# Second layer's self-loop scores and first layer's bias add moved to GpSimd and VectorE in the node phase

A Trainium2 kernel in raw Bass, reviewed for correctness before it was run.

## The reference

~~~python
import numpy as np
import jax
import jax.numpy as jnp
def _softmax(x, axis=-1):
    return jax.nn.softmax(x, axis=axis)
def _gelu(x):
    return jax.nn.gelu(x, approximate=True)
def _silu(x):
    return jax.nn.silu(x)
def _sigmoid(x):
    return jax.nn.sigmoid(x)
def _layernorm(x, axis=-1, eps=1e-05):
    m = jnp.mean(x, axis=axis, keepdims=True)
    v = jnp.var(x, axis=axis, keepdims=True)
    return (x - m) / jnp.sqrt(v + eps)
def _scatter_add(tgt, idx, src, axis=0):
    return tgt.at[idx].add(src)
def _segment_sum(src, seg, n):
    return jax.ops.segment_sum(src, seg, n)
kernel_name = 'mk_gnn_resnorm_d2_gnn_r16_177302'
def setup_inputs(seed: int=0):
    np.random.seed(seed)
    _w = jnp.asarray
    def _rec_inputs():
        import jax
        import jax.numpy as jnp
        _gk = jax.random.key(seed)
        x = -0.0001126 + 1 * jax.random.normal(jax.random.fold_in(_gk, 1), (6250, 256), jnp.float32)
        src = jax.random.randint(jax.random.fold_in(_gk, 2), (100000,), 0, 6250, jnp.int32)
        dst = jax.random.randint(jax.random.fold_in(_gk, 3), (100000,), 0, 6250, jnp.int32)
        _o = jnp.argsort(dst, stable=True)
        src = src[_o]
        dst = dst[_o]
        return (x, src, dst)
    x, src, dst = _rec_inputs()
    def _L0_gnn_setup():
        import jax, jax.numpy as jnp
        import numpy as np
        H, C = (4, 64)
        NEG_SLOPE = 0.2
        def _gatv2_layer(x, src, dst, n, Wl, Wr, att, b):
            xl = (x @ Wl).reshape(n, H, C)
            xr = (x @ Wr).reshape(n, H, C)
            e = jax.nn.leaky_relu(xl[src] + xr[dst], NEG_SLOPE)
            logits = jnp.einsum('ehc,hc->eh', e, att)
            m = jax.ops.segment_max(logits, dst, num_segments=n)
            ex = jnp.exp(logits - m[dst])
            denom = jax.ops.segment_sum(ex, dst, num_segments=n)
            alpha = ex / (denom[dst] + 1e-16)
            msg = xl[src] * alpha[:, :, None]
            out = jax.ops.segment_sum(msg, dst, num_segments=n)
            return out.reshape(n, H * C) + b
        key = jax.random.key(seed)
        ks = jax.random.split(key, 10)
        N, E, F = (1875, 30000, 256)
        x = jax.random.normal(ks[0], (N, F), dtype=jnp.float32)
        edge_index = jax.random.randint(ks[1], (2, E), 0, N, dtype=jnp.int64)
        s = 1.0 / np.sqrt(F)
        def w(k, shape):
            return jax.random.uniform(k, shape, jnp.float32, -s, s)
        return {'x': x, 'edge_index': edge_index, 'Wl1': w(ks[2], (F, H * C)), 'Wr1': w(ks[3], (F, H * C)), 'att1': w(ks[4], (H, C)), 'b1': jnp.zeros((H * C,), jnp.float32), 'Wl2': w(ks[5], (F, H * C)), 'Wr2': w(ks[6], (F, H * C)), 'att2': w(ks[7], (H, C)), 'b2': jnp.zeros((H * C,), jnp.float32)}
    _L0_gnn_all = _L0_gnn_setup()
    _L0_gnn_in = {k: v for k, v in _L0_gnn_all.items() if k in ('Wl1', 'Wr1', 'att1', 'b1', 'Wl2', 'Wr2', 'att2', 'b2')}
    del _L0_gnn_all
    def _L1_gnn_setup():
        import jax, jax.numpy as jnp
        import numpy as np
        ALPHA = 0.2
        N_NODES, N_EDGES, N_FEAT, N_HID, N_HEADS = (3125, 50000, 256, 32, 8)
        key = jax.random.key(seed)
        k_h, k_w, k_a, k_s, k_d = jax.random.split(key, 5)
        h = jax.random.normal(k_h, (N_NODES, N_FEAT), dtype=jnp.float32)
        W = jax.random.normal(k_w, (N_HEADS, N_FEAT, N_HID), dtype=jnp.float32) * 0.05
        a = jax.random.normal(k_a, (N_HEADS, 2 * N_HID), dtype=jnp.float32) * 0.05
        src = jax.random.randint(k_s, (N_EDGES,), 0, N_NODES, dtype=jnp.int32)
        dst = jax.random.randint(k_d, (N_EDGES,), 0, N_NODES, dtype=jnp.int32)
        return {'h': h, 'W': W, 'a': a, 'src': src, 'dst': dst}
    _L1_gnn_all = _L1_gnn_setup()
    _L1_gnn_in = {k: v for k, v in _L1_gnn_all.items() if k in ('W', 'a')}
    del _L1_gnn_all
    return {'x': x, 'src': src, 'dst': dst, 'L0_gnn_Wl1': _L0_gnn_in['Wl1'], 'L0_gnn_Wr1': _L0_gnn_in['Wr1'], 'L0_gnn_att1': _L0_gnn_in['att1'], 'L0_gnn_b1': _L0_gnn_in['b1'], 'L0_gnn_Wl2': _L0_gnn_in['Wl2'], 'L0_gnn_Wr2': _L0_gnn_in['Wr2'], 'L0_gnn_att2': _L0_gnn_in['att2'], 'L0_gnn_b2': _L0_gnn_in['b2'], 'L1_gnn_W': _L1_gnn_in['W'], 'L1_gnn_a': _L1_gnn_in['a']}
def reference(x, src, dst, L0_gnn_Wl1, L0_gnn_Wr1, L0_gnn_att1, L0_gnn_b1, L0_gnn_Wl2, L0_gnn_Wr2, L0_gnn_att2, L0_gnn_b2, L1_gnn_W, L1_gnn_a):
    import jax
    import jax.numpy as jnp
    def _L0_gnn_ref(x, edge_index, Wl1, Wr1, att1, b1, Wl2, Wr2, att2, b2):
        import jax, jax.numpy as jnp
        import numpy as np
        H, C = (4, 64)
        NEG_SLOPE = 0.2
        def _gatv2_layer(x, src, dst, n, Wl, Wr, att, b):
            xl = (x @ Wl).reshape(n, H, C)
            xr = (x @ Wr).reshape(n, H, C)
            e = jax.nn.leaky_relu(xl[src] + xr[dst], NEG_SLOPE)
            logits = jnp.einsum('ehc,hc->eh', e, att)
            m = jax.ops.segment_max(logits, dst, num_segments=n)
            ex = jnp.exp(logits - m[dst])
            denom = jax.ops.segment_sum(ex, dst, num_segments=n)
            alpha = ex / (denom[dst] + 1e-16)
            msg = xl[src] * alpha[:, :, None]
            out = jax.ops.segment_sum(msg, dst, num_segments=n)
            return out.reshape(n, H * C) + b
        n = x.shape[0]
        loops = jnp.arange(n, dtype=edge_index.dtype)
        src = jnp.concatenate([edge_index[0], loops])
        dst = jnp.concatenate([edge_index[1], loops])
        h = _gatv2_layer(x, src, dst, n, Wl1, Wr1, att1, b1)
        h = jax.nn.elu(h)
        h = _gatv2_layer(h, src, dst, n, Wl2, Wr2, att2, b2)
        return h
    def _L1_gnn_ref(h, W, a, src, dst):
        import jax, jax.numpy as jnp
        import numpy as np
        ALPHA = 0.2
        N_NODES, N_EDGES, N_FEAT, N_HID, N_HEADS = (3125, 50000, 256, 32, 8)
        N = h.shape[0]
        H, _, D = W.shape
        Wh = jnp.einsum('nf,hfd->hnd', h, W)
        a1, a2 = (a[:, :D], a[:, D:])
        s1 = jnp.einsum('hnd,hd->hn', Wh, a1)
        s2 = jnp.einsum('hnd,hd->hn', Wh, a2)
        e = jax.nn.leaky_relu(s1[:, src] + s2[:, dst], ALPHA)
        seg_max = jax.vmap(lambda x: jax.ops.segment_max(x, dst, num_segments=N))(e)
        ex = jnp.exp(e - seg_max[:, dst])
        denom = jax.vmap(lambda x: jax.ops.segment_sum(x, dst, num_segments=N))(ex)
        attn = ex / denom[:, dst]
        msg = attn[:, :, None] * Wh[:, src]
        out = jax.vmap(lambda m: jax.ops.segment_sum(m, dst, num_segments=N))(msg)
        return jnp.transpose(out, (1, 0, 2)).reshape(N, H * D)
    edge_index = jnp.stack([src, dst])
    x = _layernorm(x + _L0_gnn_ref(x, edge_index, L0_gnn_Wl1, L0_gnn_Wr1, L0_gnn_att1, L0_gnn_b1, L0_gnn_Wl2, L0_gnn_Wr2, L0_gnn_att2, L0_gnn_b2), axis=-1)
    x = _layernorm(x + _L1_gnn_ref(x, L1_gnn_W, L1_gnn_a, src, dst), axis=-1)
    return x
_drawn_inputs = setup_inputs
def setup_inputs(seed=0):
    import zlib
    import numpy as np
    out = dict(_drawn_inputs(seed))
    spreads = {'L0_gnn_b1': (0.0, 0.1), 'L0_gnn_b2': (0.0, 0.1)}
    factors = {'L0_gnn_Wr1': 36.158, 'L0_gnn_att1': 8.0, 'L0_gnn_Wr2': 64.0, 'L0_gnn_att2': 64.0}
    for name, (base, spread) in spreads.items():
        noise = np.random.default_rng([zlib.crc32(name.encode()), seed]).standard_normal(out[name].shape)
        drawn = base * np.exp(spread * noise) if base else spread * noise
        out[name] = jnp.asarray(drawn.astype(out[name].dtype))
    for name, factor in factors.items():
        out[name] = (out[name] * factor).astype(out[name].dtype)
    return out
~~~

## The kernel before

This version passed the check below.

Parts that the change does not touch are left out, as marked.

~~~python
from contextlib import ExitStack
import concourse.bass as bass
from concourse import mybir
P = 128
GI = 16
Q = 4
K4 = GI // Q
ATT0 = K4 - 1
D = 256
ROW = D + 8
WIN = 9 * GI - 1
BIG = 1e30
SLOPE = 0.2
EPS = 1e-5
ALU = mybir.AluOpType
ACT = mybir.ActivationFunctionType
AX = mybir.AxisListType
F32 = mybir.dt.float32
BF16 = mybir.dt.bfloat16
I32 = mybir.dt.int32
DVE = mybir.EngineType.DVE
PE = mybir.EngineType.PE
# ... lines 23 to 31 left out
def gnn_program(nc, x, src, dst, wl1, wr1, att1, b1, wl2, wr2, att2, b2, w_gat, a_gat, out):
    N = out.shape[0]
    CHUNKS = dst.shape[0]
    TILES = x.shape[0] // P
    ITEMS = CHUNKS + TILES - 1
    NG = ITEMS // GI
    NB, BS = cut(ITEMS)
    CB, CS = cut(CHUNKS)
    assert NG % 2 == 0 and NG >= 4 and N % P and TILES >= 4
    FB = 4
    LAST = N - (TILES - 1) * P
    tab = [nc.dram_tensor(f"table{l}", (TILES * P, ROW), F32, kind="Internal").ap() for l in range(3)]
    hx_dram = nc.dram_tensor("hx_dram", (TILES * P, D), F32, kind="Internal").ap()
    idx_dram = nc.dram_tensor("idx_dram", (NG, P, GI), I32, kind="Internal").ap()
    rel_dram = nc.dram_tensor("rel_dram", (ITEMS, P), BF16, kind="Internal").ap()
    key_dram = nc.dram_tensor("key_dram", (ITEMS * P + 2,), F32, kind="Internal").ap()
    flag_dram = nc.dram_tensor("flag_dram", (ITEMS, 4 * P), F32, kind="Internal").ap()
    with ExitStack() as ctx:
        def sb(name, shape, dt=F32):
            return ctx.enter_context(nc.sbuf_tensor(name, shape, dt))
        def psum(name, shape):
            return ctx.enter_context(nc.psum_tensor(name, shape, F32))
        def sem(name):
            return ctx.enter_context(nc.semaphore(name))
# ... lines 56 to 60 left out
        G = sb("gathered", [P, 2, GI, ROW])
# ... lines 62 to 72 left out
        DT = sb("DT", [P, 2, GI * P], BF16)
# ... lines 74 to 98 left out
        attpad = sb("attpad", [P, 2, P // Q + ATT0])
        g_at = [0]
        def in_g(*shape):
            words = 1
            for n in shape:
                words *= n
            a = G[:].rearrange("p b i r -> p (b i r)")[:, g_at[0]:g_at[0] + words]
            g_at[0] += words
            return a if len(shape) == 1 else a.rearrange("p (a c) -> p a c", a=shape[0])
        W = sb("W", [P, 2, 544])
        attb = sb("attb", [P, 2, D])
        bias = sb("bias", [P, D])
        ident_b = in_g(P // 2).bitcast(BF16)
        minus_b = in_g(P // 2).bitcast(BF16)
        att_pos = in_g(D)
        xr = in_g(2, D)
        hbuf = in_g(4, D)
        hT = in_g(2, D)
        r1 = in_g(2, D)
        zs = in_g(2, D)
        zsum = in_g(2, 8)
        own = in_g(4, ROW)
        res = in_g(4, D)
        tmp = in_g(4, D)
        ex = in_g(2, D)
# ... lines 124 to 150 left out
        KI = max(ITEMS, P)
# ... lines 152 to 184 left out
        xr_ready = sem("xr_ready")
        self_ready = sem("self_ready")
        split_done = sem("split_done")
        rest_done = sem("rest_done")
        middle_done = sem("middle_done")
        s3_zero = sem("s3_zero")
        s3_step = sem("s3_step")
        p0_ready = sem("p0_ready")
        p1_ready = sem("p1_ready")
        sub1_done = sem("sub1_done")
        sub2_done = sem("sub2_done")
        self_z = sem("self_z")
        self_relu = sem("self_relu")
        self_scored = sem("self_scored")
        sum_ready = sem("sum_ready")
        merge_in = sem("merge_in")
        merge_exp = sem("merge_exp")
        node_step = sem("node_step")
        stat_step = sem("stat_step")
        mean_ready = sem("mean_ready")
        rstd_step = sem("rstd_step")
        elu_step = sem("elu_step")
        o_ready = sem("o_ready")
        self_step = sem("self_step")
        den_step = sem("den_step")
        acc_zero = sem("acc_zero")
# ... lines 211 to 296 left out
        HALF = [(TILES + 1) // 2, TILES // 2]
        QUARTER = [(TILES + 3 - b) // 4 for b in range(4)]
# ... lines 299 to 340 left out
        def _(sp):
# ... lines 342 to 374 left out
            def node_loads(l, *more):
# ... lines 376 to 390 left out
                def store(t, b, h):
                    T = t + l * TILES
# ... lines 393 to 413 left out
            def group_loads(l):
                H = heads(l)
# ... lines 416 to 486 left out
        def _(pool):
# ... lines 488 to 490 left out
            nc.gpsimd.memset(xls[:], 0.0)
            nc.gpsimd.memset(attpad[:], 0.0).then_inc(pre_ones, 1)
            nc.gpsimd.iota(iota_k_i, [[1, KI]], base=0, channel_multiplier=0)
            nc.gpsimd.iota(ki[:, 1, 0:CB], [[CS, CB]], base=0, channel_multiplier=1)
            nc.gpsimd.iota(ki[:, 2, 0:NB], [[BS, NB]], base=0, channel_multiplier=1).then_inc(pre_iota, 1)
            pool.wait_ge(pre_v, PV_COL)
            for b in range(NB):
                for to, frm in ((g_dst, dst), (g_src, src)):
                    nc.gpsimd.indirect_dma_start(
                        out=to[:, b, :], out_offset=None, in_=frm,
                        in_offset=bass.IndirectOffsetOnAxis(ap=ki[0:BS, 0, b:b + 1], axis=0)).then_inc(pre_gather, 16)
            def carry_wait(word=0):
                nc.gpsimd.tensor_tensor(pool_pad[:, word:word + 1], zeros[:, 0:1], zeros[:, 0:1], ALU.add)
            def node_pool(l):
                def clear(t, b, h):
                    if not (static(t) and t == 0 and l == 1):
                        pool.wait_ge(acc_zero, t + (l - 1) * TILES)
                    pool.wait_ge(acc_read, t + ((l - 1) * TILES + 1))
                    carry_wait(1)
                    if l == 2:
# ... lines 511 to 514 left out
                def rest(t, b, h):
                    if not (static(t) and t == 0):
                        pool.wait_ge(split_done, t)
                    pool.wait_ge(xr_ready, t + 1)
                    carry_wait(2)
                    nc.gpsimd.tensor_tensor(r1[:, b, :], xr[:, b, :], part(t, 0), ALU.subtract).then_inc(rest_done, 1)
                def low(t, b, h):
                    pool.wait_ge(middle_done, t + 1)
                    carry_wait(3)
                    nc.gpsimd.tensor_tensor(part(t, 2), r1[:, b, :], part(t, 1), ALU.subtract).then_inc(split_done, 1)
                def later_rest(t, b, h):
                    if not static(t) or t >= OWN:
                        rest(t, b, h)
                def later_low(t, b, h):
                    if not static(t) or t >= OWN:
                        low(t, b, h)
                if l == 2:
                    pool.wait_ge(edge_done, 2)
                if l == 0:
                    tiles(pool, (later_low, 2), (later_rest, 1), apart=8)
                else:
                    tiles(pool, (clear, 0))
                pool.wait_ge(mm_done, (l + 1) * TILES)
                if l == 0:
                    pool.wait_ge(split_done, TILES)
                if l < 2:
                    pool.wait_ge(self_ready, (l + 1) * TILES)
                if l > 0:
                    pool.wait_ge(h_ready, l * TILES)
                if l == 2:
                    for b in range(4):
                        pool.wait_ge(hx_stored[b], 16 * QUARTER[b])
                for b in range(2):
                    pool.wait_ge(stored[b], 16 * HALF[b] * (l + 1))
            def gathers(l):
                nc.gpsimd.sem_inc(slots_free, (2 * GI, 2 * GI - 7, 1)[l])
                def body(gh, b):
                    pool.wait_ge(idx_in[b], 16)
                    take(pool, (idx_in[b], 16))
                    for i in range(GI):
                        if l < 2 or i % 4 == 0:
                            pool.wait_ge(slots_free, 1)
                            take(pool, (slots_free, 1))
                        nc.gpsimd.indirect_dma_start(
                            out=G[:, b, i, :], out_offset=None, in_=tab[l],
                            in_offset=bass.IndirectOffsetOnAxis(ap=idx[:, b, i:i + 1], axis=0)).then_inc(landed[b][i], 16)
                pool.addr_align(256, max_nops=0)
                with pool.Fori(0, NG // 2) as j:
# ... lines 563 to 568 left out
        def _(act):
# ... lines 570 to 589 left out
            def node_act(l):
                def exponent(t, b, h):
                    act.wait_ge(o_ready, t + 1)
                    if not (static(t) and t < 2):
                        act.wait_ge(h_ready, t - 1)
                    nc.scalar.activation(ex[:, b, :], tmp[:, b, :], ACT.Exp).then_inc(elu_exp, 1)
                def normal(t, b, h):
                    act.wait_ge(var_ready, t + ((l - 2) * TILES + 1))
# ... lines 598 to 603 left out
                    nc.scalar.activation(hbuf[:, b, :], pSum[b], ACT.Identity, scale=small[:, 3, b, 0:1],
                                         bias=small[:, 3, b, 1:2]).then_inc(h_ready, 1)
                def root(t, b, h):
                    if b % 2:
# ... lines 608 to 610 left out
                    take(act, (mean_ready, n))
                    nc.scalar.activation(small[:, 3, b:b + n, 2], small[:, 1, b:b + n, 1], ACT.Sqrt, bias=eps_col[:]).then_inc(std_ready, 1)
                def turned(t, b, h):
                    b, h = by_two(b, h) if l == 2 else (b, h)
                    act.wait_ge(h_turned, t + (l * TILES + 1))
                    if not (l == 0 and static(t) and t < 2):
                        act.wait_ge(mm_done, t + (l * TILES - 1))
                    nc.scalar.activation(hT[:, b, :], pZ[:, b, 0:D], ACT.Copy).then_inc(ht_ready, 1)
                def products(t, b, h):
                    T = t + l * TILES
# ... lines 621 to 631 left out
                    if l == 2:
                        nc.scalar.activation(s_all[:, bass.ds(t, 1), :].rearrange("p o h -> p (o h)"), pX[:, b, ROW:ROW + 8], ACT.Copy)
                    width = ROW if l == 2 else D + 4
                    nc.scalar.activation(xls[:, b, 0:width], pX[:, b, 0:width], ACT.Copy).then_inc(xls_ready, 1)
                    if l == 0:
                        nc.scalar.activation(xr[:, b, :], pR[:, b, 0:D], ACT.Copy)
                        nc.scalar.activation(part(t, 0), pR[:, b, 0:D], ACT.Copy).then_inc(xr_ready, 1)
                def middle(t, b, h):
                    act.wait_ge(rest_done, t + 1)
                    nc.scalar.activation(part(t, 1), r1[:, b, :], ACT.Copy).then_inc(middle_done, 1)
                def part0(t, b, h):
                    act.wait_ge(mm_done, t + (TILES + 1))
                    nc.scalar.activation(part(t, 0), pR[:, b, 0:D], ACT.Copy).then_inc(p0_ready, 1)
                def part1(t, b, h):
                    act.wait_ge(sub1_done, t + 1)
                    nc.scalar.activation(part(t, 1), pR[:, b, 0:D], ACT.Copy).then_inc(p1_ready, 1)
                def part2(t, b, h):
                    act.wait_ge(sub2_done, t + 1)
                    nc.scalar.activation(part(t, 2), pR[:, b, 0:D], ACT.Copy).then_inc(xr_ready, 1)
                def self_rise(t, b, h):
                    act.wait_ge(self_z, t + 1)
                    if not (static(t) and t < 2):
                        act.wait_ge(self_scored, t - 1)
                    nc.scalar.activation(reluT[:, b, :], pL[:, 0:D], ACT.Relu).then_inc(self_relu, 1)
                def merge(t, b, h):
                    late = EARLY - 1 if l == 1 else EARLY - 2
                    if static(t) and t in (0, late):
                        part = slice(0, 4 * EARLY) if t == 0 else slice(4 * EARLY, 4 * TILES)
                        act.wait_ge(merge_in, 2 * l - (1 if t == 0 else 0))
                        for k in range(2):
                            ins = nc.scalar.activation(nd[:, 3 + k, part], nd[:, 3 + k, part], ACT.Exp)
                        ins.then_inc(merge_exp, 1)
                if l == 0:
                    tiles(act, (turned, 0), (products, 1), (middle, 2), (indices, 0), apart=APART)
                elif l == 1:
                    tiles(act, (merge, 0), (part0, 3), (turned, 2), (products, 3), (part1, 3), (self_rise, 4), (exponent, 0), (part2, 3))
                elif l == 2:
                    tiles(act, (merge, 0), (normal, 4), (root, 2), (products, 5), (turned, 4), ring=4)
                else:
                    tiles(act, (normal, 4), (root, 2), ring=4)
            def edge_act(l):
                H = heads(l)
                def linear(r):
                    if l == 2:
                        nc.scalar.activation(per_h(lin, 8), G[:, r, :, D:ROW], ACT.Copy).then_inc(lin_ready, 1)
                    else:
                        nc.scalar.activation(by_turn(lin[:], 8), G[:, r, :, D:ROW].rearrange("p (k a) h -> p a h k", a=Q), ACT.Copy).then_inc(lin_ready, 1)
                up, settle, state = tally()
                def body(gh, b, first, second, late):
                    c = 1 - b
                    for i in range(GI):
# ... lines 683 to 688 left out
                        if second and i == 0:
                            act.wait_ge(logits_done, up(logits_done))
                            nc.scalar.activation(cT[:], pL[:, 0:P], ACT.Copy).then_inc(logits_ready, 1)
                            nc.scalar.activation(first_row[:, 0:1], DT[:, c, 0:1], ACT.Copy).then_inc(logits_copied, 1)
                        if second and i == 6:
                            act.wait_ge(dif_turned, up(dif_turned))
                            if l == 2:
                                nc.scalar.activation(G[:, c, :, D:ROW], per_h(pM[:, P:2 * P], H), ACT.Exp).then_inc(ex_ready, 1)
                            else:
                                nc.scalar.activation(G[:, c, :, D:D + H].rearrange("p (k a) h -> p a h k", a=Q), by_turn(pM[:, P:2 * P], H),
                                                     ACT.Exp).then_inc(ex_ready, 1)
                        if second and i == 9:
                            act.wait_ge(fx_spread, up(fx_spread))
                            nc.scalar.activation(resc[:, 0:H], pM[:, 264:264 + H], ACT.Identity, scale=first_row[:, 0:1],
                                                 bias=first_row[:, 1:2]).then_inc(resc_ready, 1)
                        if first and l < 2:
                            act.wait_ge(zt_done, up(zt_done))
                            nc.scalar.activation(relu_slot(i), z_slot(i), ACT.Relu).then_inc(relu_done, 1)
                        if second and i == 2:
                            act.wait_ge(ends_turned, up(ends_turned))
# ... lines 709 to 715 left out
                            ins.then_inc(rows_ready, 1)
                            nc.scalar.activation(first_row[:, 1:2], DT[:, c, 0:1], ACT.Copy, scale=-1.0, bias=1.0).then_inc(dt_free, 1)
                        if second and i == 6:
                            nc.scalar.activation(me[:], pM[:, 0:P], ACT.Copy).then_inc(m_ready, 1)
                        if second and i == 7:
                            act.wait_ge(drop_ready, up(drop_ready))
# ... lines 722 to 732 left out
        def _(pe):
            pe.wait_ge(pre_v, PV_CMP)
            pe.wait_ge(pre_ones, 1)
            for b in range(NB):
                for j in range(CB):
                    mm = nc.tensor.matmul(pM[0:BS, b:b + 1], cmp[:, j, b * BS:(b + 1) * BS], ones_b[0:CS, 0:1],
                                          start=(j == 0), stop=(j == CB - 1))
            mm.then_inc(pre_pe, 1)
            pe.wait_ge(pre_v, PV_COL)
            def row_turn(bank, colf):
# ... lines 743 to 762 left out
            def node_pe(l):
# ... lines 764 to 776 left out
                def total(t, b, h):
                    pe.wait_ge(acc_read, t + ((l - 1) * TILES + 1))
                    nc.tensor.matmul(pSum[b], ident[:], tmp[:, b, :], start=False, stop=True).then_inc(sum_ready, 1)
                def turn_h(t, b, h):
                    T = t + l * TILES
# ... lines 782 to 788 left out
                    for q in range(2):
                        mm = nc.tensor.transpose(pZ[:, two, q * P:(q + 1) * P], hbuf[:, b, q * P:(q + 1) * P], ident[:])
                    mm.then_inc(h_turned, 1)
                def products(t, b, h):
                    T = t + l * TILES
                    b = b % 2
                    pe.wait_ge(ht_ready, T + 1)
                    if not (l == 0 and static(t) and t < 2):
                        pe.wait_ge(xls_ready, T - 1)
                    if l < 2 and not (l == 0 and static(t) and t < 2):
                        pe.wait_ge(xr_ready, T - 1)
                    width = 272 if l == 2 else D + 4
                    for q in range(2):
                        mm = nc.tensor.matmul(pX[:, b, 0:width], hT[:, b, q * P:(q + 1) * P], W[:, q, 0:width],
                                              start=(q == 0), stop=(q == 1))
                    if l < 2:
                        for q in range(2):
                            mm = nc.tensor.matmul(pR[:, b, 0:D], hT[:, b, q * P:(q + 1) * P], W[:, q, D + 4:2 * D + 4],
                                                  start=(q == 0), stop=(q == 1))
                    mm.then_inc(mm_done, 1)
                def rest1(t, b, h):
                    pe.wait_ge(p0_ready, t + 1)
                    nc.tensor.matmul(pR[:, b, 0:D], minus_b, part(t, 0), start=False, stop=True,
                                     skip_group_check=True).then_inc(sub1_done, 1)
                def rest2(t, b, h):
                    pe.wait_ge(p1_ready, t + 1)
                    nc.tensor.matmul(pR[:, b, 0:D], minus_b, part(t, 1), start=False, stop=True,
                                     skip_group_check=True).then_inc(sub2_done, 1)
                def self_sum(t, b, h):
                    pe.wait_ge(xr_ready, t + (TILES + 1))
                    pe.wait_ge(xls_ready, t + (TILES + 1))
                    if not (static(t) and t == 0):
                        pe.wait_ge(self_relu, t)
                    for q in range(2):
                        half = slice(q * P, (q + 1) * P)
                        for n in range(3):
                            nc.tensor.matmul(pL[:, half], x3[:, bass.ds(t, 1), n, half].rearrange("p o c -> p (o c)"), ident_b,
                                             start=(n == 0), stop=False)
                        mm = nc.tensor.matmul(pL[:, half], xls[:, b, half], ident[:], is_transpose=True, start=False, stop=True)
                    mm.then_inc(self_z, 1)
                def self_score(t, b, h):
                    pe.wait_ge(self_relu, t + 1)
                    if static(t) and t == 0:
                        pe.wait_ge(att_ready, 2)
                    pe.wait_ge(self_ready, t + TILES)
                    for q in range(2):
                        mm = nc.tensor.matmul(pM[:, 0:4], reluT[:, b, q * P:(q + 1) * P], att_column(q), start=(q == 0), stop=(q == 1))
                    mm.then_inc(self_scored, 1)
                if l == 0:
                    tiles(pe, (turn_h, 0), (products, 1), (indices, 0), apart=APART)
                elif l == 1:
                    tiles(pe, (self_sum, 4), (rest1, 3), (products, 2), (rest2, 3), (self_score, 4), (turn_h, 1))
                elif l == 2:
                    tiles(pe, (products, 5), (turn_h, 4), (residual, 0), (total, 0), ring=4)
                else:
                    tiles(pe, (residual, 0), (total, 0), ring=4)
            def edge_pe(l):
                H = heads(l)
                if l != 1:
                    pe.wait_ge(split_done, TILES + l // 2)
                if l < 2:
                    pe.wait_ge(xr_ready, (l + 1) * TILES)
                    pe.wait_ge(self_ready, (l + 1) * TILES)
                    pe.wait_ge(att_ready, l + 1)
                up, settle, state = tally()
                settled = {3: wg_done, 4: added, 5: relu_done, 7: scan_done, 9: carry_ready, 10: dif_ready, 11: dt_ready, 12: fx_ready, 13: lin_ready,
                           14: logits_copied}
                def body(gh, b, first, second, late):
# ... lines 857 to 866 left out
                    def expand(i, freed):
# ... lines 868 to 872 left out
                        if l == 2:
                            for s in range(3):
                                mm = nc.tensor.matmul(pL[:, 0:P], s3[:, bass.ds(tk[i], 1), s, GI - 1 - i:9 * GI - 1 - i].rearrange("p o c -> p (o c)"),
                                                      moving, start=(i == 0 and s == 0), stop=False)
                                if freed and s == 0:
                                    mm.then_inc(slots_free, 1)
                            return
                        for q in range(2):
                            half = slice(q * P, (q + 1) * P)
                            for s in range(3):
                                mm = nc.tensor.matmul(z_slot(i)[:, half], x3[:, bass.ds(tk[i], 1), s, half].rearrange("p o c -> p (o c)"),
                                                      moving, start=(s == 0), stop=False)
                                if freed and q == 0 and s == 0:
                                    mm.then_inc(slots_free, 1)
                            if q == 0:
                                pe.wait_ge(landed[b][i], here)
                            mm = nc.tensor.matmul(z_slot(i)[:, half], G[:, b, i, half], ident[:], is_transpose=True, start=False, stop=True)
                        mm.then_inc(zt_done, 1)
                    def scores(k, more):
                        pe.wait_ge(relu_done, up(relu_done, more))
# ... lines 893 to 896 left out
                    for i in range(GI):
                        freed = (l < 2 or i % 4 == 0) and (late if i <= GI // 2 else second)
                        if second and i == 6:
                            pe.wait_ge(dif_ready, up(dif_ready))
                            nc.tensor.transpose(pM[:, P:2 * P], dif[:], ident[:])
                            nc.tensor.transpose(pM[:, 0:P], mT[:], ident[:]).then_inc(dif_turned, 1)
                        if first and l < 2:
                            expand(i, freed)
                        if second and i == 0:
# ... lines 906 to 908 left out
                            nc.tensor.matmul(pL[:, 0:P], lin[:], ident[:], is_transpose=True,
                                             start=False, stop=True).then_inc(logits_done, 1)
                        if first and l < 2 and i > 0 and i % Q == 0:
                            if second and i == Q:
# ... lines 913 to 953 left out
        def _(dve):
# ... lines 955 to 1036 left out
            def column_sums(l, q, s):
                H = heads(l)
# ... lines 1039 to 1047 left out
                wlink(v.tensor_tensor(b_rest, bias[:], b_high, ALU.subtract))
                wlink(v.tensor_copy(b_mid, b_rest))
                wlink(v.tensor_tensor(b_rest, b_rest, b_mid, ALU.subtract))
                wlink(v.tensor_scalar(bias3, b_high, ident[:, 0:1], None, ALU.mult))
                wlink(v.scalar_tensor_tensor(bias3, b_mid, ident[:, 1:2], bias3, ALU.mult, ALU.add))
                wlink(v.scalar_tensor_tensor(bias3, b_rest, ident[:, 2:3], bias3, ALU.mult, ALU.add))
            def first_weights():
                dve.wait_ge(w_in, W_IN[0])
                for q in range(2):
                    column_sums(0, q, 0)
                v.tensor_scalar(att_pos, attb[:, 0, :], 1.0 - SLOPE, None, ALU.mult).then_inc(w_ready, 1)
            def identities():
                v.tensor_copy(ident_b, ident[:])
                v.tensor_scalar(minus_b, ident[:], -1.0, None, ALU.mult).then_inc(w_ready, 1)
            def scale_attention(l):
                dve.wait_ge(att_in, 64 * (l + 1))
                v.tensor_scalar(attpad[:], attpad[:], 1.0 - SLOPE, None, ALU.mult).then_inc(att_ready, 1)
            def node_dve(l):
                H = heads(l - 1)
                HT = H * TILES
                of_nodes = nd.rearrange("p s n -> p (s n)")
                den1, e0, rd, wn, wx, top = (of_nodes[:, s * HT:(s + 1) * HT].rearrange("p (t h) -> p t h", h=H) if s < 3 or l < 3 else None
                                             for s in range(6))
                def dlink(ins):
                    n_den[0] += 1
# ... lines 1073 to 1098 left out
                def of_tile(ap, t):
                    return ap[:, bass.ds(t, 1), :].rearrange("p o h -> p (o h)").unsqueeze(2).to_broadcast([P, H, D // H])
                def combine(t, b, h):
                    merged(t, b, h)
                    if static(t) and t == EARLY - 1:
                        denominators(slice(EARLY, TILES), 1)
                def merged_two(t, b, h):
# ... lines 1106 to 1116 left out
                    if l == 3:
                        v.tensor_tensor(by_head(tmp[:, of, :]), by_head(num), spread_heads(rd), ALU.mult).then_inc(acc_read, n)
                    else:
                        for k in range(n):
                            dve.wait_ge(own_in[b + k], (h + (HALF[b + k] if b + k < 2 else 0) + 1) * 16)
                        mine = by_head(own[:, of, 0:D])
                        v.tensor_tensor(mine, mine, spread_heads(wx), ALU.mult)
                        v.tensor_tensor(by_head(tmp[:, of, :]), by_head(num), spread_heads(wn), ALU.mult).then_inc(node_step, n)
                        dve.wait_ge(node_step, t + ((l - 1) * TILES + n))
                        v.tensor_tensor(tmp[:, of, :], tmp[:, of, :], own[:, of, 0:D], ALU.add).then_inc(acc_read, n)
                    if static(t) and t == EARLY - 2:
                        denominators(slice(EARLY, TILES), 1)
                def merged(t, b, h):
# ... lines 1130 to 1132 left out
                        dve.wait_ge(sum_ready, t + ((l - 2) * TILES - 3))
                    if l == 1 and not (static(t) and t < 2):
                        dve.wait_ge(h_ready, t - 1)
                    if l == 3:
                        v.tensor_tensor(hv(to), hv(num), of_tile(rd, t), ALU.mult).then_inc(acc_read, 1)
                        return
                    dve.wait_ge(own_in[b], (h + (l - 1) * (HALF[b] if b < 2 else 0) + 1) * 16)
                    v.tensor_tensor(hv(own[:, b, 0:D]), hv(own[:, b, 0:D]), of_tile(wx, t), ALU.mult)
                    v.tensor_tensor(hv(to), hv(num), of_tile(wn, t), ALU.mult).then_inc(node_step, 1)
                    dve.wait_ge(node_step, t + ((l - 1) * TILES + 1))
                    v.tensor_tensor(to, to, own[:, b, 0:D], ALU.add).then_inc(acc_read, 1)
                    if l == 1:
                        dve.wait_ge(acc_read, t + 1)
                        v.tensor_tensor(to, to, bias[:], ALU.add).then_inc(o_ready, 1)
                        if static(t) and t == 2:
                            scale_attention(1)
                def stats(t, b, h):
                    dve.wait_ge(sum_ready, t + ((l - 2) * TILES + 1))
                    if not (static(t) and t < 4):
                        dve.wait_ge(h_ready, t + ((l - 1) * TILES - 3))
                    v.bn_stats(small[:, 0, b, 0:6], pSum[b]).then_inc(stat_step, 1)
                    dve.wait_ge(stat_step, 1)
                    v.bn_aggr(small[:, 1, b, 0:2], small[:, 0, b, 0:6]).then_inc(mean_ready, 1)
                    take(dve, (stat_step, 1))
                def finish(t, b, h):
                    if b % 2:
# ... lines 1159 to 1162 left out
                    to = small[:, 3, b:b + n, :]
                    v.reciprocal(to[:, :, 0], to[:, :, 2]).then_inc(rstd_step, 1)
                    dve.wait_ge(rstd_step, 1)
                    take(dve, (rstd_step, 1))
                    v.scalar_tensor_tensor(to[:, :, 1], small[:, 1, b:b + n, 0], -1.0, to[:, :, 0], ALU.mult, ALU.mult).then_inc(var_ready, n)
                def elu(t, b, h):
                    dve.wait_ge(elu_exp, t + 1)
                    if not (static(t) and t < 2):
                        dve.wait_ge(h_turned, t + (l * TILES - 1))
                    v.tensor_scalar(ex[:, b, :], ex[:, b, :], 1.0, -1.0, ALU.min, ALU.add).then_inc(elu_step, 1)
                    dve.wait_ge(elu_step, t + 1)
                    v.scalar_tensor_tensor(hbuf[:, b, :], tmp[:, b, :], 0.0, ex[:, b, :], ALU.max, ALU.add).then_inc(h_ready, 1)
                def self_add(t, b, h):
                    dve.wait_ge(self_scored, t + 1)
                    dve.wait_ge(xls_ready, t + (TILES + 1))
                    mine = selfs[:, bass.ds(t, 1), :].rearrange("p o h -> p (o h)")
                    v.tensor_tensor(mine, pM[:, 0:4], mine, ALU.add).then_inc(self_ready, 1)
                def self_score(t, b, h):
                    T = t
                    dve.wait_ge(xls_ready, T + 1)
                    dve.wait_ge(xr_ready, T + 1)
                    z = zs[:, b, :]
                    v.tensor_tensor(z, xls[:, b, 0:D], xr[:, b, :], ALU.add).then_inc(self_step, 1)
                    dve.wait_ge(self_step, T * 3 + 1)
                    v.scalar_tensor_tensor(z, z, 0.0, att_pos, ALU.max, ALU.mult).then_inc(self_step, 1)
                    dve.wait_ge(self_step, T * 3 + 2)
                    v.tensor_reduce(zsum[:, b, 0:4], z.rearrange("p (h c) -> p h c", h=4), AX.X, ALU.add).then_inc(self_step, 1)
                    dve.wait_ge(self_step, T * 3 + 3)
                    v.tensor_tensor(selfs[:, bass.ds(t, 1), :].rearrange("p o h -> p (o h)"), zsum[:, b, 0:4], xls[:, b, D:D + 4],
                                    ALU.add).then_inc(self_ready, 1)
                def own_rest(t, b, h):
                    if static(t) and t < OWN:
                        if t > 1:
                            dve.wait_ge(split_done, t - 1)
                        v.tensor_tensor(r1[:, b, :], xr[:, b, :], part(t, 0), ALU.subtract).then_inc(rest_done, 1)
                def own_low(t, b, h):
                    if static(t) and t < OWN:
                        dve.wait_ge(middle_done, t + 1)
                        v.tensor_tensor(part(t, 2), r1[:, b, :], part(t, 1), ALU.subtract).then_inc(split_done, 1)
                if l == 1:
                    identities()
                if l > 0:
                    denominators(slice(0, EARLY), 0)
                if l == 0:
                    tiles(dve, (self_score, 0), (own_low, 2), (own_rest, 0), (indices, 0), apart=APART)
                elif l == 1:
                    tiles(dve, (combine, 0), (elu, 1), (self_add, 4))
                else:
                    tiles(dve, (finish, 4), (merged_two, 0), (stats, 2), ring=4)
                if l == 2:
                    def rows_of(n):
                        return s3[:, :, n, GI - 1:WIN].rearrange("p t (h i) -> p t h i", i=GI)[:, :, :, 0]
                    def slink(ins, n):
                        ins.then_inc(s3_step, 1)
                        dve.wait_ge(s3_step, n)
                    dve.wait_ge(xls_ready, 3 * TILES)
                    dve.wait_ge(s3_zero, TILES)
                    slink(v.tensor_copy(rows_of(0), s_all), 1)
                    slink(v.tensor_tensor(s_all, s_all, rows_of(0), ALU.subtract), 2)
# ... lines 1222 to 1224 left out
            def edge_dve(l):
                H = heads(l)
                RW = H * (GI + 1)
                HG = P
# ... lines 1229 to 1234 left out
                def spread(b):
                    dve.wait_ge(relb_in[b], 16)
                    v.tensor_scalar(DT[:, b, :], DT[:, b, :], iota_part[:, 0:1], None, ALU.is_equal).then_inc(dt_ready, 1)
                    take(dve, (relb_in[b], 16))
                spread(0)
                if l == 0:
                    clear_sums()
                    dve.wait_ge(xr_ready, TILES)
                    dve.wait_ge(xls_ready, TILES)
                    pre(v.tensor_copy(pS[:, :, IOTA:IOTA + P], iota_row[:].unsqueeze(1).to_broadcast([P, 4, P])))
                up, settle, state = tally()
# ... lines 1246 to 1370 left out
PV_CMP, PV_COL, PV_REL, PV_FLAG, PV_END = 7, 12, 23, 29, 30
OWN = 6
REL_TURNED, REL_COPIED, REL_STORED = OWN + 11, OWN + 11, OWN + 12
SRC_TURNED, SRC_COPIED, SHIFTED = OWN + 13, OWN + 13, OWN + 16
FLAGS = OWN + 18
FLAGS_STORED, LAST_TURNED, LAST_COPIED = FLAGS + 11, FLAGS + 10, FLAGS + 10
APART = FLAGS + 12
W_IN = [48, 112, 192]
W_STEPS = [6, 12, 27]
EARLY = 4
IOTA = 288
def kernel(**inputs):
# ... lines 1383 to 1400 left out
    aps = [nc.dram_tensor(f"in_{k}", a.shape, mybir.dt.from_np(a.dtype), kind="ExternalInput").ap() for k, a in arrays.items()]
    out = nc.dram_tensor("out_0", (n, D), F32, kind="ExternalOutput").ap()
# ... lines 1403 to 1406 left out
~~~

## The change

In the node phase between the two GATv2 layers, the self-loop attention score ran as PE products, a ScalarE relu and a second PE product through pL and pM. The change computes it by the first layer's formula: ScalarE keeps an fp32 copy of xr, GpSimd adds xls and xr into `zs`, and VectorE applies relu times attention and reduces per head. The bias add also moves from VectorE to GpSimd. PE loses work in this phase, and `ident_b` and two semaphores disappear.

~~~diff
--- before.py
+++ after.py
@@ -107,9 +107,8 @@
             return a if len(shape) == 1 else a.rearrange("p (a c) -> p a c", a=shape[0])
         W = sb("W", [P, 2, 544])
         attb = sb("attb", [P, 2, D])
         bias = sb("bias", [P, D])
-        ident_b = in_g(P // 2).bitcast(BF16)
         minus_b = in_g(P // 2).bitcast(BF16)
         att_pos = in_g(D)
         xr = in_g(2, D)
         hbuf = in_g(4, D)
@@ -193,10 +192,8 @@
         p1_ready = sem("p1_ready")
         sub1_done = sem("sub1_done")
         sub2_done = sem("sub2_done")
         self_z = sem("self_z")
-        self_relu = sem("self_relu")
-        self_scored = sem("self_scored")
         sum_ready = sem("sum_ready")
         merge_in = sem("merge_in")
         merge_exp = sem("merge_exp")
         node_step = sem("node_step")
@@ -527,12 +524,25 @@
                         rest(t, b, h)
                 def later_low(t, b, h):
                     if not static(t) or t >= OWN:
                         low(t, b, h)
+                def biased(t, b, h):
+                    pool.wait_ge(acc_read, t + 1)
+                    nc.gpsimd.tensor_tensor(tmp[:, b, :], tmp[:, b, :], bias[:], ALU.add).then_inc(o_ready, 1)
+                def self_sum(t, b, h):
+                    pool.wait_ge(p0_ready, t + 1)
+                    pool.wait_ge(xls_ready, t + (TILES + 1))
+                    if not (static(t) and t < 2):
+                        pool.wait_ge(self_ready, t + (TILES - 1))
+                    nc.gpsimd.tensor_tensor(zs[:, b, :], xls[:, b, 0:D], xr[:, b, :], ALU.add).then_inc(self_z, 1)
+                if l == 1:
+                    pool.wait_ge(w_in, W_IN[1])
                 if l == 2:
                     pool.wait_ge(edge_done, 2)
                 if l == 0:
                     tiles(pool, (later_low, 2), (later_rest, 1), apart=8)
+                elif l == 1:
+                    tiles(pool, (biased, 0), (clear, 0), (self_sum, 4))
                 else:
                     tiles(pool, (clear, 0))
                 pool.wait_ge(mm_done, (l + 1) * TILES)
                 if l == 0:
@@ -640,20 +650,18 @@
                     act.wait_ge(rest_done, t + 1)
                     nc.scalar.activation(part(t, 1), r1[:, b, :], ACT.Copy).then_inc(middle_done, 1)
                 def part0(t, b, h):
                     act.wait_ge(mm_done, t + (TILES + 1))
+                    if not (static(t) and t < 2):
+                        act.wait_ge(self_z, t - 1)
+                    nc.scalar.activation(xr[:, b, :], pR[:, b, 0:D], ACT.Copy)
                     nc.scalar.activation(part(t, 0), pR[:, b, 0:D], ACT.Copy).then_inc(p0_ready, 1)
                 def part1(t, b, h):
                     act.wait_ge(sub1_done, t + 1)
                     nc.scalar.activation(part(t, 1), pR[:, b, 0:D], ACT.Copy).then_inc(p1_ready, 1)
                 def part2(t, b, h):
                     act.wait_ge(sub2_done, t + 1)
                     nc.scalar.activation(part(t, 2), pR[:, b, 0:D], ACT.Copy).then_inc(xr_ready, 1)
-                def self_rise(t, b, h):
-                    act.wait_ge(self_z, t + 1)
-                    if not (static(t) and t < 2):
-                        act.wait_ge(self_scored, t - 1)
-                    nc.scalar.activation(reluT[:, b, :], pL[:, 0:D], ACT.Relu).then_inc(self_relu, 1)
                 def merge(t, b, h):
                     late = EARLY - 1 if l == 1 else EARLY - 2
                     if static(t) and t in (0, late):
                         part = slice(0, 4 * EARLY) if t == 0 else slice(4 * EARLY, 4 * TILES)
@@ -663,9 +671,9 @@
                         ins.then_inc(merge_exp, 1)
                 if l == 0:
                     tiles(act, (turned, 0), (products, 1), (middle, 2), (indices, 0), apart=APART)
                 elif l == 1:
-                    tiles(act, (merge, 0), (part0, 3), (turned, 2), (products, 3), (part1, 3), (self_rise, 4), (exponent, 0), (part2, 3))
+                    tiles(act, (merge, 0), (part0, 3), (turned, 2), (products, 3), (part1, 3), (exponent, 0), (part2, 3))
                 elif l == 2:
                     tiles(act, (merge, 0), (normal, 4), (root, 2), (products, 5), (turned, 4), ring=4)
                 else:
                     tiles(act, (normal, 4), (root, 2), ring=4)
@@ -813,32 +821,12 @@
                 def rest2(t, b, h):
                     pe.wait_ge(p1_ready, t + 1)
                     nc.tensor.matmul(pR[:, b, 0:D], minus_b, part(t, 1), start=False, stop=True,
                                      skip_group_check=True).then_inc(sub2_done, 1)
-                def self_sum(t, b, h):
-                    pe.wait_ge(xr_ready, t + (TILES + 1))
-                    pe.wait_ge(xls_ready, t + (TILES + 1))
-                    if not (static(t) and t == 0):
-                        pe.wait_ge(self_relu, t)
-                    for q in range(2):
-                        half = slice(q * P, (q + 1) * P)
-                        for n in range(3):
-                            nc.tensor.matmul(pL[:, half], x3[:, bass.ds(t, 1), n, half].rearrange("p o c -> p (o c)"), ident_b,
-                                             start=(n == 0), stop=False)
-                        mm = nc.tensor.matmul(pL[:, half], xls[:, b, half], ident[:], is_transpose=True, start=False, stop=True)
-                    mm.then_inc(self_z, 1)
-                def self_score(t, b, h):
-                    pe.wait_ge(self_relu, t + 1)
-                    if static(t) and t == 0:
-                        pe.wait_ge(att_ready, 2)
-                    pe.wait_ge(self_ready, t + TILES)
-                    for q in range(2):
-                        mm = nc.tensor.matmul(pM[:, 0:4], reluT[:, b, q * P:(q + 1) * P], att_column(q), start=(q == 0), stop=(q == 1))
-                    mm.then_inc(self_scored, 1)
                 if l == 0:
                     tiles(pe, (turn_h, 0), (products, 1), (indices, 0), apart=APART)
                 elif l == 1:
-                    tiles(pe, (self_sum, 4), (rest1, 3), (products, 2), (rest2, 3), (self_score, 4), (turn_h, 1))
+                    tiles(pe, (rest1, 3), (products, 2), (rest2, 3), (turn_h, 1))
                 elif l == 2:
                     tiles(pe, (products, 5), (turn_h, 4), (residual, 0), (total, 0), ring=4)
                 else:
                     tiles(pe, (residual, 0), (total, 0), ring=4)
@@ -1056,9 +1044,9 @@
                 for q in range(2):
                     column_sums(0, q, 0)
                 v.tensor_scalar(att_pos, attb[:, 0, :], 1.0 - SLOPE, None, ALU.mult).then_inc(w_ready, 1)
             def identities():
-                v.tensor_copy(ident_b, ident[:])
+                v.tensor_scalar(att_pos, attb[:, 0, :], 1.0 - SLOPE, None, ALU.mult)
                 v.tensor_scalar(minus_b, ident[:], -1.0, None, ALU.mult).then_inc(w_ready, 1)
             def scale_attention(l):
                 dve.wait_ge(att_in, 64 * (l + 1))
                 v.tensor_scalar(attpad[:], attpad[:], 1.0 - SLOPE, None, ALU.mult).then_inc(att_ready, 1)
@@ -1141,10 +1129,8 @@
                     v.tensor_tensor(hv(to), hv(num), of_tile(wn, t), ALU.mult).then_inc(node_step, 1)
                     dve.wait_ge(node_step, t + ((l - 1) * TILES + 1))
                     v.tensor_tensor(to, to, own[:, b, 0:D], ALU.add).then_inc(acc_read, 1)
                     if l == 1:
-                        dve.wait_ge(acc_read, t + 1)
-                        v.tensor_tensor(to, to, bias[:], ALU.add).then_inc(o_ready, 1)
                         if static(t) and t == 2:
                             scale_attention(1)
                 def stats(t, b, h):
                     dve.wait_ge(sum_ready, t + ((l - 2) * TILES + 1))
@@ -1172,12 +1158,17 @@
                     v.tensor_scalar(ex[:, b, :], ex[:, b, :], 1.0, -1.0, ALU.min, ALU.add).then_inc(elu_step, 1)
                     dve.wait_ge(elu_step, t + 1)
                     v.scalar_tensor_tensor(hbuf[:, b, :], tmp[:, b, :], 0.0, ex[:, b, :], ALU.max, ALU.add).then_inc(h_ready, 1)
                 def self_add(t, b, h):
-                    dve.wait_ge(self_scored, t + 1)
+                    dve.wait_ge(self_z, t + 1)
+                    z = zs[:, b, :]
+                    v.scalar_tensor_tensor(z, z, 0.0, att_pos, ALU.max, ALU.mult).then_inc(self_step, 1)
+                    dve.wait_ge(self_step, t * 2 + (3 * TILES + 1))
+                    v.tensor_reduce(zsum[:, b, 0:4], z.rearrange("p (h c) -> p h c", h=4), AX.X, ALU.add).then_inc(self_step, 1)
+                    dve.wait_ge(self_step, t * 2 + (3 * TILES + 2))
                     dve.wait_ge(xls_ready, t + (TILES + 1))
                     mine = selfs[:, bass.ds(t, 1), :].rearrange("p o h -> p (o h)")
-                    v.tensor_tensor(mine, pM[:, 0:4], mine, ALU.add).then_inc(self_ready, 1)
+                    v.tensor_tensor(mine, zsum[:, b, 0:4], mine, ALU.add).then_inc(self_ready, 1)
                 def self_score(t, b, h):
                     T = t
                     dve.wait_ge(xls_ready, T + 1)
                     dve.wait_ge(xr_ready, T + 1)
@@ -1205,9 +1196,9 @@
                     denominators(slice(0, EARLY), 0)
                 if l == 0:
                     tiles(dve, (self_score, 0), (own_low, 2), (own_rest, 0), (indices, 0), apart=APART)
                 elif l == 1:
-                    tiles(dve, (combine, 0), (elu, 1), (self_add, 4))
+                    tiles(dve, (combine, 0), (elu, 1), (self_add, 5))
                 else:
                     tiles(dve, (finish, 4), (merged_two, 0), (stats, 2), ring=4)
                 if l == 2:
                     def rows_of(n):
~~~

## The check

The check is the build for the chip, then a run in the instruction-level simulator with its race detector on. The run must end, and the outputs must be finite and agree with the reference within bounds. The ways it can end:

A. it passes
B. a data race: two accesses to the same memory (SBUF, PSUM or DRAM) that nothing orders, a PSUM bank conflict among them
C. a semaphore race: a wait that different increments can meet, or an increment or clear that is not ordered with a wait and can change what the wait sees
D. deadlock or hang: instructions wait on each other for ever, whether the build finds the cycle, the simulator stops, or the run times out
E. NaN or inf turns up in an output or on the way
F. wrong values: finite, but they differ from the reference by more than the check allows
G. a read of memory that was never written or still holds another tile's data, or an access out of bounds
H. the build refuses the kernel: no space, an operand or instruction that the hardware rules do not allow, or a check of the builder such as low-precision accumulation
I. the chip stops the program with an error

## The review, before the run

**G handed to the gathers (highest risk).** `minus_b`, `att_pos`, `xr`, `zs` and `zsum` are carved out of `gathered`. With `ident_b` gone, `minus_b` is words 0..63, inside `G[:, 0, 0, :]` (words 0..263). The first gather of `gathers(1)` writes exactly that slot. Pool credits `slots_free` itself, so only the waits at the end of `node_pool(1)` and `idx_in` hold that gather back. With 49 tiles those waits are mm_done ≥ 98, self_ready ≥ 98, h_ready ≥ 49 and `stored`.

PE reads `minus_b` in `rest1` and `rest2` at lag 3; `products` is at lag 2. The last mm_done comes at step 50. `rest1(48)` and `rest2(48)` run at step 51, so mm_done does not cover them.

- Before: PE `self_sum` waited for `xr_ready`, which follows `part2`, hence sub2_done. The chain self_z, self_relu, self_scored, self_ready therefore put every read of `minus_b` before self_ready = 98.
- After: of its own tile's signals, Pool `self_sum` waits only for `p0_ready` and `xls_ready`. ScalarE's order in step 51 is part0(48), products(48), part1(48), part2(48). Both signals are raised before part1 waits for sub1_done. Self_ready = 98 now covers `rest2(47)`, through part2(47) in step 50, but neither `rest1(48)` nor `rest2(48)`.
- h_ready concerns the ELU only. `stored` should follow xls_ready.
- `pe.wait_ge(xr_ready, (l + 1) * TILES)` in `edge_pe` holds PE, not Pool. The `split_done` wait in `node_pool` is for l == 0 only.

So a DMA write and two PE weight reads of the same bytes have no visible order. In time the reads probably finish first, because the store's completion is slow, but a happens-before detector does not accept that. Only an `xr_ready` or `sub2_done` dependence hidden in SP's index loads could rescue it, and SP has no evident need for one.

**Other G users.** The reads of `att_pos`, `zs` and `zsum` end at self_ready. Reads of `xr` end at self_z, which precedes it. `tmp` and `ex` end at h_ready; `hbuf` and `hT` end at mm_done. Safe.

**att_pos.** It is rewritten in `identities` ahead of `minus_b`, whose increment is on w_ready. The chain through h_ready, mm_done, p0_ready and self_z orders it before `self_add`. `attb[:, 0, :]` should hold att2, as W_IN[1] adds four loads.

**xr and zs reuse.** `part0(t)` waits self_z ≥ t-1, so Pool has finished t-2. Pool waits self_ready ≥ t+48, which is `self_add(t-2)`. The fp32 copy precedes `p0_ready`, so `rest1` has not yet changed pR.

**Counts.** `self_step` is 147 after layer 0, and then two per tile: waits 3·TILES+2t+1 and +2 are right. `o_ready` and `self_z` each get one increment per tile.

**bias and tmp.** Pool waits `W_IN[1]` and acc_read ≥ t+1. ScalarE waits o_ready, and VectorE reuses `tmp` only after h_ready. A later bias load gated on mm_done = 98 lies behind every Pool add.

**Deadlock.** At step s, `self_add(s-5)` needs Pool step s-1, which needs VectorE `combine(s-1)` and ScalarE step s-2. `part0(s-3)` needs Pool step s-1. `exponent(s)` needs `biased(s)`, which needs `combine(s)`. No cycle. Odd lags with ring 2 already exist.

**Values and operands.** 0.8·att·relu(z) plus the linear part already in `selfs` matches layer 0's formula. The new GpSimd operands are all SBUF fp32 with equal shapes, and `zsum` is written before it is read.

Least trust: the end of `node_pool(1)`, where self_ready no longer stands for the last tile's reads of `minus_b`.

A 0.17, B 0.71, C 0.03, D 0.04, E 0.01, F 0.02, G 0.01, H 0.01, I 0.00
Forecast: B.

## The result

The version failed with a data race.

~~~text
RaceCondition: Single-core race (core 0)
WRITE(gathered) without proper synchronization with prior op READ(gathered) which is PE instruction #10290, but this WRITE is only synchronized with PE instructions through #10288. The current op is SDMA packets on SWDGE queue 0 (qPoolDynamic) engines 0,1,2,3,4,5,6,7,8,9,10,11,12,13,14,15 (#848 on engine 0).
Prior Instruction I-10187 :  PE Matmult wait:S[p1_ready]>=49 out=[dt.float32@pS_set+1024:[[2048, 128], [1, 256]]] in=[dt.bfloat16@x3_set+37120:[[37632, 128], [1, 256]], dt.bfloat16@gathered_set:[[16896, 128], [1, 128]]] start_tensor_calc=False stop_tensor_calc=True tile_size=(128, 128) tile_position=(0, 0)  update:S[sub2_done]++1
Current Instruction I-1852 :  PL DMACopy out=[dt.float32@gathered_set:[[8448, 128], [1, 264]]] in=[dt.float32@table1_set:[[264, 6272], [1, 264]], dt.int32@idx_set:[[32, 128], [1, 1]], R[Pool_last_index_1850]] queue=qPoolDynamic mode=Copy oob_is_err=True cce_op=AluOpType.bypass single_packet=False ant_dge_precooked=False  update:S[landed0_0]+=16
~~~

## The repair

A later version passed the same check. Against the failing version:

~~~diff
--- before.py
+++ after.py
@@ -543,18 +543,20 @@
                 elif l == 1:
                     tiles(pool, (biased, 0), (clear, 0), (self_sum, 4))
                 else:
                     tiles(pool, (clear, 0))
                 pool.wait_ge(mm_done, (l + 1) * TILES)
                 if l == 0:
                     pool.wait_ge(split_done, TILES)
                 if l < 2:
                     pool.wait_ge(self_ready, (l + 1) * TILES)
+                if l == 1:
+                    pool.wait_ge(sub2_done, TILES)
                 if l > 0:
                     pool.wait_ge(h_ready, l * TILES)
                 if l == 2:
                     for b in range(4):
                         pool.wait_ge(hx_stored[b], 16 * QUARTER[b])
                 for b in range(2):
                     pool.wait_ge(stored[b], 16 * HALF[b] * (l + 1))
             def gathers(l):
                 nc.gpsimd.sem_inc(slots_free, (2 * GI, 2 * GI - 7, 1)[l])
~~~

## Why

**The memory.** `minus_b` is carved out of `gathered` by `in_g`. In the failing version it is the first carve-out, so it occupies words 0..63. The first gather of a group at `b = 0` writes `G[:, b, i, :]` with i = 0, which is words 0..263. The two overlapped before the change as well: `minus_b` then lay at words 64..127. Removing `ident_b` only moved the overlap. What changed is the ordering.

**The two instructions.**
- The message's PE read waits `S[p1_ready]>=49`. In `rest2` that wait is `t + 1`, so t = 48, the last of 49 tiles (6272 / 128).
- Its x3 offset agrees: 48·3·256 + 256 = 37120 is part 1 of tile 48. Its other operand is `gathered_set` as bf16 from offset 0, which is `minus_b`.
- The write reads `table1_set` and updates `landed0_0`, so it is layer 1's gather for b = 0, i = 0. `gathers(1)` credits `slots_free` with 2·16 − 7 = 25 from Pool itself, so this first gather needs no credit from PE.

**What held the gather back before.** `node_pool(1)` ends with waits on mm_done, self_ready, h_ready and `stored`. PE `self_sum(48)` waited `xr_ready` at 48 + 50 = 98. That count comes from `part2(48)`, which waits `sub2_done` ≥ 49. From there self_z, self_relu and self_scored led to self_ready = 98. The old self_ready therefore implied that `rest2(48)` had finished.

**What the change removed.** The new Pool `self_sum` waits for `p0_ready`, `xls_ready` and, from the third tile on, the `self_ready` of two tiles before. For tile 48, ScalarE raises the first two in `part0` and `products`, ahead of `part1` and `part2`, and the third is `self_add(46)`. The last mm_done comes from `products` at lag 2, one step before `rest1(48)` and `rest2(48)` at lag 3. The other Pool waits do not order those two either, as the message shows; the increments of `stored` are not printed.

ScalarE runs `part2(47)` before `part0(48)`, so self_ready = 98 still implies `rest2(47)`. After it PE has only `rest1(48)` and `rest2(48)` left in the node phase. If each matmul takes one number, these are #10288, #10289 and #10290. That matches "only synchronized with PE instructions through #10288". The numbering is an inference, since the message describes only #10290.

**The repair.** For l == 1, Pool now executes `pool.wait_ge(sub2_done, TILES)` before it leaves `node_pool`. `rest2` increments `sub2_done` once per tile, 49 in all, and the visible code only waits on it without taking from it. The wait passes only after `rest2(48)` has completed. PE issues `rest1(48)` earlier, and the Trainium skill's "TensorE: Matmul & The Clock Gate" says matmuls complete in program order, so it is covered too.

This is a cure: the DMA is issued after a real completion signal of the last reader. The repair holds nothing but this wait and its `if`. The moved bias add, the new score arithmetic, the `self_step` counts and the lag of 5 on `self_add` stayed as they were, and the repaired version passed.

The evidence does not settle whether `rest1(48)` would have been reported on its own.

## On a chip

The missing order would be just as real on a chip: a gather landing early would replace `minus_b` with table rows, and the third bf16 part of the last tile's xr would come out wrong. Whether it strikes depends on timing, because Pool also waits for a table store first, and the Trainium skill's "DMA: Bandwidth & Descriptors" gives a DMA a fixed cost of about 2 µs. This rests on the code and that page; nothing was run on a chip.

## The review in hindsight

The review forecast B and named the right buffer, reader and writer. The deciding step was to ask what self_ready = 98 still implied once its producer had moved: "Self_ready = 98 now covers `rest2(47)`, through part2(47) in step 50, but neither `rest1(48)` nor `rest2(48)`." It got there by laying out ScalarE's order within one step and comparing the lags of `products` and `rest2` on PE. The tool's bound at #10288 agrees with that count, taking one number per matmul.

It also checked that the other waits at the end of `node_pool(1)` offered no other path, and it kept open only a dependence inside the index loads that were not visible. The failing run shows there was none. The remark that the reads probably finish first in time was rightly not taken as an ordering.

## What to carry to other kernels

When work moves off an engine, list every semaphore chain that ran through the removed instructions, and ask which later waits relied on that chain for something they do not name. Here self_ready meant "the scores are done", but it also carried "PE has finished with `minus_b`". When scratch lies inside a buffer that a DMA will overwrite, check the last trip of each reader against the final waits, with the pipeline lags written out. A wait on the completion semaphore of each engine's last reader names the dependence directly.
